# Where ScalarE issues layer 0's high-part rounding in the steady-state phase loop

A Trainium2 kernel in raw Bass, reviewed for correctness before it was run.

## The reference

~~~python
import numpy as np
import jax
import jax.numpy as jnp
def _softmax(x, axis=-1):
    return jax.nn.softmax(x, axis=axis)
def _gelu(x):
    return jax.nn.gelu(x, approximate=True)
def _silu(x):
    return jax.nn.silu(x)
def _sigmoid(x):
    return jax.nn.sigmoid(x)
def _layernorm(x, axis=-1, eps=1e-05):
    m = jnp.mean(x, axis=axis, keepdims=True)
    v = jnp.var(x, axis=axis, keepdims=True)
    return (x - m) / jnp.sqrt(v + eps)
def _scatter_add(tgt, idx, src, axis=0):
    return tgt.at[idx].add(src)
def _segment_sum(src, seg, n):
    return jax.ops.segment_sum(src, seg, n)
kernel_name = 'mk_dlrm_tower_d1_rec_r8_0ac960'
def setup_inputs(seed: int=0):
    np.random.seed(seed)
    _w = jnp.asarray
    def _rec_inputs():
        import jax
        import jax.numpy as jnp
        _tk = jax.random.key(seed)
        dense_ctx = jax.random.normal(jax.random.fold_in(_tk, 190), (512, 16), jnp.float32)
        ids = jnp.stack([jax.random.randint(jax.random.fold_in(_tk, 200 + f), (512,), 0, v, jnp.int32) for f, v in enumerate([125000, 1250, 12500, 1000, 1250, 1250, 1000, 1000, 12500, 1000, 12500, 12500, 125000, 12500, 1250, 125000, 12500, 1000, 12500, 125000, 1000, 12500, 12500, 1250, 125000, 12500, 1000, 1000, 12500, 1250, 1250, 125000, 1000, 125000, 12500, 125000, 1250, 1000, 125000])], axis=1)
        tbl_0 = 0.05 * jax.random.normal(jax.random.fold_in(_tk, 500 + 0), (125000, 16), jnp.float32)
        tbl_1 = 0.05 * jax.random.normal(jax.random.fold_in(_tk, 500 + 1), (1250, 16), jnp.float32)
        tbl_2 = 0.05 * jax.random.normal(jax.random.fold_in(_tk, 500 + 2), (12500, 16), jnp.float32)
        tbl_3 = 0.05 * jax.random.normal(jax.random.fold_in(_tk, 500 + 3), (1000, 16), jnp.float32)
        tbl_4 = 0.05 * jax.random.normal(jax.random.fold_in(_tk, 500 + 4), (1250, 16), jnp.float32)
        tbl_5 = 0.05 * jax.random.normal(jax.random.fold_in(_tk, 500 + 5), (1250, 16), jnp.float32)
        tbl_6 = 0.05 * jax.random.normal(jax.random.fold_in(_tk, 500 + 6), (1000, 16), jnp.float32)
        tbl_7 = 0.05 * jax.random.normal(jax.random.fold_in(_tk, 500 + 7), (1000, 16), jnp.float32)
        tbl_8 = 0.05 * jax.random.normal(jax.random.fold_in(_tk, 500 + 8), (12500, 16), jnp.float32)
        tbl_9 = 0.05 * jax.random.normal(jax.random.fold_in(_tk, 500 + 9), (1000, 16), jnp.float32)
        tbl_10 = 0.05 * jax.random.normal(jax.random.fold_in(_tk, 500 + 10), (12500, 16), jnp.float32)
        tbl_11 = 0.05 * jax.random.normal(jax.random.fold_in(_tk, 500 + 11), (12500, 16), jnp.float32)
        tbl_12 = 0.05 * jax.random.normal(jax.random.fold_in(_tk, 500 + 12), (125000, 16), jnp.float32)
        tbl_13 = 0.05 * jax.random.normal(jax.random.fold_in(_tk, 500 + 13), (12500, 16), jnp.float32)
        tbl_14 = 0.05 * jax.random.normal(jax.random.fold_in(_tk, 500 + 14), (1250, 16), jnp.float32)
        tbl_15 = 0.05 * jax.random.normal(jax.random.fold_in(_tk, 500 + 15), (125000, 16), jnp.float32)
        tbl_16 = 0.05 * jax.random.normal(jax.random.fold_in(_tk, 500 + 16), (12500, 16), jnp.float32)
        tbl_17 = 0.05 * jax.random.normal(jax.random.fold_in(_tk, 500 + 17), (1000, 16), jnp.float32)
        tbl_18 = 0.05 * jax.random.normal(jax.random.fold_in(_tk, 500 + 18), (12500, 16), jnp.float32)
        tbl_19 = 0.05 * jax.random.normal(jax.random.fold_in(_tk, 500 + 19), (125000, 16), jnp.float32)
        tbl_20 = 0.05 * jax.random.normal(jax.random.fold_in(_tk, 500 + 20), (1000, 16), jnp.float32)
        tbl_21 = 0.05 * jax.random.normal(jax.random.fold_in(_tk, 500 + 21), (12500, 16), jnp.float32)
        tbl_22 = 0.05 * jax.random.normal(jax.random.fold_in(_tk, 500 + 22), (12500, 16), jnp.float32)
        tbl_23 = 0.05 * jax.random.normal(jax.random.fold_in(_tk, 500 + 23), (1250, 16), jnp.float32)
        tbl_24 = 0.05 * jax.random.normal(jax.random.fold_in(_tk, 500 + 24), (125000, 16), jnp.float32)
        tbl_25 = 0.05 * jax.random.normal(jax.random.fold_in(_tk, 500 + 25), (12500, 16), jnp.float32)
        tbl_26 = 0.05 * jax.random.normal(jax.random.fold_in(_tk, 500 + 26), (1000, 16), jnp.float32)
        tbl_27 = 0.05 * jax.random.normal(jax.random.fold_in(_tk, 500 + 27), (1000, 16), jnp.float32)
        tbl_28 = 0.05 * jax.random.normal(jax.random.fold_in(_tk, 500 + 28), (12500, 16), jnp.float32)
        tbl_29 = 0.05 * jax.random.normal(jax.random.fold_in(_tk, 500 + 29), (1250, 16), jnp.float32)
        tbl_30 = 0.05 * jax.random.normal(jax.random.fold_in(_tk, 500 + 30), (1250, 16), jnp.float32)
        tbl_31 = 0.05 * jax.random.normal(jax.random.fold_in(_tk, 500 + 31), (125000, 16), jnp.float32)
        tbl_32 = 0.05 * jax.random.normal(jax.random.fold_in(_tk, 500 + 32), (1000, 16), jnp.float32)
        tbl_33 = 0.05 * jax.random.normal(jax.random.fold_in(_tk, 500 + 33), (125000, 16), jnp.float32)
        tbl_34 = 0.05 * jax.random.normal(jax.random.fold_in(_tk, 500 + 34), (12500, 16), jnp.float32)
        tbl_35 = 0.05 * jax.random.normal(jax.random.fold_in(_tk, 500 + 35), (125000, 16), jnp.float32)
        tbl_36 = 0.05 * jax.random.normal(jax.random.fold_in(_tk, 500 + 36), (1250, 16), jnp.float32)
        tbl_37 = 0.05 * jax.random.normal(jax.random.fold_in(_tk, 500 + 37), (1000, 16), jnp.float32)
        tbl_38 = 0.05 * jax.random.normal(jax.random.fold_in(_tk, 500 + 38), (125000, 16), jnp.float32)
        _rk = jax.random.fold_in(_tk, 7)
        W_top1 = 0.0606339 * jax.random.normal(jax.random.fold_in(_tk, 801), (272, 512), jnp.float32)
        W_top2 = 0.0441942 * jax.random.normal(jax.random.fold_in(_tk, 802), (512, 256), jnp.float32)
        W_top3 = 0.0625 * jax.random.normal(jax.random.fold_in(_tk, 803), (256, 1), jnp.float32)
        b_top1 = jnp.zeros((512,), jnp.float32)
        b_top2 = jnp.zeros((256,), jnp.float32)
        return (dense_ctx, ids, tbl_0, tbl_1, tbl_2, tbl_3, tbl_4, tbl_5, tbl_6, tbl_7, tbl_8, tbl_9, tbl_10, tbl_11, tbl_12, tbl_13, tbl_14, tbl_15, tbl_16, tbl_17, tbl_18, tbl_19, tbl_20, tbl_21, tbl_22, tbl_23, tbl_24, tbl_25, tbl_26, tbl_27, tbl_28, tbl_29, tbl_30, tbl_31, tbl_32, tbl_33, tbl_34, tbl_35, tbl_36, tbl_37, tbl_38, W_top1, b_top1, W_top2, b_top2, W_top3)
    dense_ctx, ids, tbl_0, tbl_1, tbl_2, tbl_3, tbl_4, tbl_5, tbl_6, tbl_7, tbl_8, tbl_9, tbl_10, tbl_11, tbl_12, tbl_13, tbl_14, tbl_15, tbl_16, tbl_17, tbl_18, tbl_19, tbl_20, tbl_21, tbl_22, tbl_23, tbl_24, tbl_25, tbl_26, tbl_27, tbl_28, tbl_29, tbl_30, tbl_31, tbl_32, tbl_33, tbl_34, tbl_35, tbl_36, tbl_37, tbl_38, W_top1, b_top1, W_top2, b_top2, W_top3 = _rec_inputs()
    def _L0_rec_setup():
        import jax, jax.numpy as jnp
        import numpy as np
        B, F0, D = (256, 39, 16)
        LAYER_SIZES = [128, 128, 128]
        key = jax.random.key(seed)
        ks = jax.random.split(key, 1 + 2 * len(LAYER_SIZES))
        inputs = jax.random.normal(ks[0], (B, F0, D), dtype=jnp.float32)
        out = {'inputs': inputs}
        field_nums = [F0]
        for i, size in enumerate(LAYER_SIZES):
            fk = field_nums[-1]
            fan_in = F0 * fk
            scale = np.sqrt(2.0 / (fan_in + size)).astype(np.float32)
            out[f'w{i}'] = jax.random.normal(ks[1 + 2 * i], (F0, fk, size), dtype=jnp.float32) * scale
            out[f'b{i}'] = jnp.zeros((size,), dtype=jnp.float32)
            field_nums.append(size // 2)
        return out
    _L0_rec_all = _L0_rec_setup()
    _L0_rec_in = {k: v for k, v in _L0_rec_all.items() if k in ('w0', 'w1', 'w2', 'b0', 'b1', 'b2')}
    del _L0_rec_all
    return {'dense_ctx': dense_ctx, 'ids': ids, 'tbl_0': tbl_0, 'tbl_1': tbl_1, 'tbl_2': tbl_2, 'tbl_3': tbl_3, 'tbl_4': tbl_4, 'tbl_5': tbl_5, 'tbl_6': tbl_6, 'tbl_7': tbl_7, 'tbl_8': tbl_8, 'tbl_9': tbl_9, 'tbl_10': tbl_10, 'tbl_11': tbl_11, 'tbl_12': tbl_12, 'tbl_13': tbl_13, 'tbl_14': tbl_14, 'tbl_15': tbl_15, 'tbl_16': tbl_16, 'tbl_17': tbl_17, 'tbl_18': tbl_18, 'tbl_19': tbl_19, 'tbl_20': tbl_20, 'tbl_21': tbl_21, 'tbl_22': tbl_22, 'tbl_23': tbl_23, 'tbl_24': tbl_24, 'tbl_25': tbl_25, 'tbl_26': tbl_26, 'tbl_27': tbl_27, 'tbl_28': tbl_28, 'tbl_29': tbl_29, 'tbl_30': tbl_30, 'tbl_31': tbl_31, 'tbl_32': tbl_32, 'tbl_33': tbl_33, 'tbl_34': tbl_34, 'tbl_35': tbl_35, 'tbl_36': tbl_36, 'tbl_37': tbl_37, 'tbl_38': tbl_38, 'W_top1': W_top1, 'b_top1': b_top1, 'W_top2': W_top2, 'b_top2': b_top2, 'W_top3': W_top3, 'L0_rec_w0': _L0_rec_in['w0'], 'L0_rec_w1': _L0_rec_in['w1'], 'L0_rec_w2': _L0_rec_in['w2'], 'L0_rec_b0': _L0_rec_in['b0'], 'L0_rec_b1': _L0_rec_in['b1'], 'L0_rec_b2': _L0_rec_in['b2']}
def reference(dense_ctx, ids, tbl_0, tbl_1, tbl_2, tbl_3, tbl_4, tbl_5, tbl_6, tbl_7, tbl_8, tbl_9, tbl_10, tbl_11, tbl_12, tbl_13, tbl_14, tbl_15, tbl_16, tbl_17, tbl_18, tbl_19, tbl_20, tbl_21, tbl_22, tbl_23, tbl_24, tbl_25, tbl_26, tbl_27, tbl_28, tbl_29, tbl_30, tbl_31, tbl_32, tbl_33, tbl_34, tbl_35, tbl_36, tbl_37, tbl_38, W_top1, b_top1, W_top2, b_top2, W_top3, L0_rec_w0, L0_rec_w1, L0_rec_w2, L0_rec_b0, L0_rec_b1, L0_rec_b2):
    import jax
    import jax.numpy as jnp
    def _L0_rec_ref(inputs, w0, w1, w2, b0, b1, b2):
        import jax, jax.numpy as jnp
        import numpy as np
        B, F0, D = (256, 39, 16)
        LAYER_SIZES = [128, 128, 128]
        x0 = inputs
        xk = inputs
        params = [(w0, b0), (w1, b1), (w2, b2)]
        n_layers = len(params)
        direct = []
        for idx, (W, b) in enumerate(params):
            z = jnp.einsum('bhd,bkd,hks->bsd', x0, xk, W) + b[None, :, None]
            z = jax.nn.relu(z)
            if idx != n_layers - 1:
                half = z.shape[1] // 2
                xk = z[:, :half, :]
                direct.append(z[:, half:, :])
            else:
                direct.append(z)
        logit = jnp.sum(jnp.concatenate(direct, axis=1), axis=-1)
        return logit
    e = jnp.stack([tbl_0[ids[:, 0]], tbl_1[ids[:, 1]], tbl_2[ids[:, 2]], tbl_3[ids[:, 3]], tbl_4[ids[:, 4]], tbl_5[ids[:, 5]], tbl_6[ids[:, 6]], tbl_7[ids[:, 7]], tbl_8[ids[:, 8]], tbl_9[ids[:, 9]], tbl_10[ids[:, 10]], tbl_11[ids[:, 11]], tbl_12[ids[:, 12]], tbl_13[ids[:, 13]], tbl_14[ids[:, 14]], tbl_15[ids[:, 15]], tbl_16[ids[:, 16]], tbl_17[ids[:, 17]], tbl_18[ids[:, 18]], tbl_19[ids[:, 19]], tbl_20[ids[:, 20]], tbl_21[ids[:, 21]], tbl_22[ids[:, 22]], tbl_23[ids[:, 23]], tbl_24[ids[:, 24]], tbl_25[ids[:, 25]], tbl_26[ids[:, 26]], tbl_27[ids[:, 27]], tbl_28[ids[:, 28]], tbl_29[ids[:, 29]], tbl_30[ids[:, 30]], tbl_31[ids[:, 31]], tbl_32[ids[:, 32]], tbl_33[ids[:, 33]], tbl_34[ids[:, 34]], tbl_35[ids[:, 35]], tbl_36[ids[:, 36]], tbl_37[ids[:, 37]], tbl_38[ids[:, 38]]], axis=1)
    z = _L0_rec_ref(e, L0_rec_w0, L0_rec_w1, L0_rec_w2, L0_rec_b0, L0_rec_b1, L0_rec_b2)
    z = z.reshape(z.shape[0], -1)
    h = jnp.concatenate([z, dense_ctx], axis=1)
    h = jnp.maximum(h @ W_top1 + b_top1, 0.0)
    h = jnp.maximum(h @ W_top2 + b_top2, 0.0)
    y = h @ W_top3
    return y
_drawn_inputs = setup_inputs
def setup_inputs(seed=0):
    import zlib
    import numpy as np
    out = dict(_drawn_inputs(seed))
    spreads = {'b_top1': (0.0, 2.0),
     'b_top2': (0.0, 2.0),
     'L0_rec_b0': (0.0, 0.34),
     'L0_rec_b1': (0.0, 0.545),
     'L0_rec_b2': (0.0, 0.8)}
    factors = {'tbl_0': 8.0,
     'tbl_1': 8.0,
     'tbl_2': 8.0,
     'tbl_3': 8.0,
     'tbl_4': 8.0,
     'tbl_5': 8.0,
     'tbl_6': 8.0,
     'tbl_7': 8.0,
     'tbl_8': 8.0,
     'tbl_9': 8.0,
     'tbl_10': 8.0,
     'tbl_11': 8.0,
     'tbl_12': 8.0,
     'tbl_13': 8.0,
     'tbl_14': 8.0,
     'tbl_15': 8.0,
     'tbl_16': 8.0,
     'tbl_17': 8.0,
     'tbl_18': 8.0,
     'tbl_19': 8.0,
     'tbl_20': 8.0,
     'tbl_21': 8.0,
     'tbl_22': 8.0,
     'tbl_23': 8.0,
     'tbl_24': 8.0,
     'tbl_25': 8.0,
     'tbl_26': 8.0,
     'tbl_27': 8.0,
     'tbl_28': 8.0,
     'tbl_29': 8.0,
     'tbl_30': 8.0,
     'tbl_31': 8.0,
     'tbl_32': 8.0,
     'tbl_33': 8.0,
     'tbl_34': 8.0,
     'tbl_35': 8.0,
     'tbl_36': 8.0,
     'tbl_37': 8.0,
     'tbl_38': 8.0,
     'L0_rec_w0': 8.0,
     'L0_rec_w1': 6.402,
     'L0_rec_w2': 4.94,
     'dense_ctx': 8.0}
    for name, (base, spread) in spreads.items():
        noise = np.random.default_rng([zlib.crc32(name.encode()), seed]).standard_normal(out[name].shape)
        drawn = base * np.exp(spread * noise) if base else spread * noise
        out[name] = jnp.asarray(drawn.astype(out[name].dtype))
    for name, factor in factors.items():
        out[name] = (out[name] * factor).astype(out[name].dtype)
    return out
~~~

## The kernel before

This version passed the check below.

~~~python
import concourse.bass as bass
from concourse import mybir
from contextlib import ExitStack
BATCH, FIELDS, DIM = 512, 39, 16
PART = 128
OUT = 128
KEEP = OUT // 2
SUB = 32
N = DIM * SUB
CHUNKS = BATCH // SUB
BY = PART // SUB
GATHERS = -(-FIELDS // BY)
ROT = FIELDS // 2 + 1
ROT_PER_TILE = PART // FIELDS
T0 = -(-ROT // ROT_PER_TILE)
TURN = FIELDS + 1
ROWS0 = ROT_PER_TILE * TURN
LAST0 = (ROT - (T0 - 1) * ROT_PER_TILE) * TURN
T1 = -(-FIELDS // 2)
SKEW = 11
LAST = T1 - 1
TIMES = 5
LINES = TIMES * FIELDS
GT = 2
G0 = -(-T0 // GT)
G1 = T1 // GT
GROUPS = {0: G0, 1: G1, 2: G1}
KIND = {0: "vwww", 1: "vwgvgwvgww", 2: "vgwvwggvww"}
TAKEN = {0: (1, 0, 2, 3), 1: (1, 0, 2, 3, 5, 4, 6, 8, 7, 9), 2: (2, 0, 1, 4, 3, 8, 5, 9, 6, 7)}
WHOLE_SLOTS = 4
RAW_SLOTS = 2
PART_SLOTS = {"v": 2, "g": 2}
LAG = 2
HALF_TILE_AT = 8
SECTION = 4
SECTIONS = T1 // SECTION
STORES = 2 * BY
FOLDS = 3
FIRST_ROWS, FIRST_KEPT = 11, 2
H1, H2, DENSE = 512, 256, 16
DENSE_AT = (0, 32, 64)
DENSE_ROWS = DENSE_AT[-1] + DENSE
def tiles_of(layer, g):
    return range(GT * g, min(T0 if layer == 0 else T1 - 1, GT * g + GT))
def groups_of(layer, kind):
    return [g for g in range(GROUPS[layer]) if KIND[layer][g] in kind]
def whole_tiles(layer):
    return [t for g in groups_of(layer, "w") for t in tiles_of(layer, g)]
def split_tiles(layer):
    return [t for g in groups_of(layer, "vg") for t in tiles_of(layer, g)]
def tower(nc, A, fields, out):
    fp32, fp32r, i32 = mybir.dt.float32, mybir.dt.float32r, mybir.dt.int32
    ALU, ACT = mybir.AluOpType, mybir.ActivationFunctionType
    RELU = ACT.Relu
    with ExitStack() as ctx:
        def sb(name, shape, dt=fp32):
            return ctx.enter_context(nc.sbuf_tensor(name, shape, dt))
        def bank(name):
            return ctx.enter_context(nc.psum_tensor(name, [PART, N], fp32))
        def sem(name):
            return ctx.enter_context(nc.semaphore(name))
        W = {n: len(whole_tiles(n)) for n in range(3)}
        P0, P1, P2 = (len(split_tiles(n)) for n in range(3))
        PARTS = P0 + P1 + P2 + 2
        w = [sb(f"w{n}", [PART, W[n], OUT]) for n in range(3)]
        w_high = sb("w_high", [PART, PARTS, OUT], fp32r)
        w_low = sb("w_low", [PART, PARTS, OUT], fp32r)
        wt3 = sb("wt3", [PART, H2 // PART])
        bias = sb("bias", [PART, 3])
        bt1 = sb("bt1", [PART, H1 // PART])
        bt2 = sb("bt2", [PART, H2 // PART])
        ident = sb("ident", [PART, PART])
        ids_all = sb("ids_all", [PART, CHUNKS, GATHERS], i32)
        base = sb("base", [PART, GATHERS], i32)
        rows_all = ids_all
        emb = [sb(f"emb{n}", [PART, GATHERS * DIM]) for n in range(2)]
        xt = sb("xt", [PART, 2, PART])
        rot = sb("rot", [PART, T0, N])
        rep = sb("rep", [ROWS0, N])
        bc = [sb(f"bc{n}", [PART, T1, N]) for n in range(2)]
        whole = sb("whole", [PART, WHOLE_SLOTS, GT, N])
        raw = sb("raw", [PART, RAW_SLOTS, GT, N])
        high = {k: sb(f"high_{k}", [PART, PART_SLOTS[k], GT, N], fp32r) for k in "vg"}
        low = {k: sb(f"low_{k}", [PART, PART_SLOTS[k], GT, N], fp32r) for k in "vg"}
        stack_raw = sb("stack_raw", [PART, N])
        stack = sb("stack", [PART, N], fp32r)
        direct01 = [sb(f"direct01_{n}", [PART, N]) for n in range(2)]
        direct2 = sb("direct2", [PART, N])
        halves = [sb(f"sum{n}", [PART, n * SUB]) for n in (8, 4, 2)]
        logits = sb("logits", [PART, 2, BATCH])
        dense = logits[:, :, :].rearrange("p a b -> p (a b)")[:, 0:BATCH // PART * DENSE_ROWS].rearrange("p (j r) -> p j r", r=DENSE_ROWS)
        dense_parts = sb("dense_parts", [DENSE_ROWS, BATCH], fp32r)
        rows = bc[1][:, :, :].rearrange("p a n -> p (a n)").rearrange("p (t s) -> p t s", s=OUT)
        to_split = rows[:, 0:PARTS, :]
        w0_rev = rows[:, PARTS:PARTS + T0, :]
        wt1 = bc[0][:, 0:2, :]
        wt1_dense = bc[0][0:DENSE_ROWS, 2, :].rearrange("p (a s) -> p a s", s=OUT)
        wt1_parts = w_high[0:DENSE_ROWS, 0:H1 // OUT, :]
        wt2 = bc[0][:, 3:5, :].rearrange("p a (b n) -> p (a b) n", n=H2)
        h1 = whole[:, 0:2].rearrange("p a b n -> p (a b) n")
        h2 = whole[:, 2]
        y = whole[0:1, 3, 0]
        z = [bank(f"z{n}") for n in range(3)]
        xk = [bank(f"xk{n}") for n in range(2)]
        left = bank("left")
        raw_bank = ctx.enter_context(nc.psum_tensor("raw_bank", [PART, GT, N], fp32))
        left0 = left[0:ROWS0, :]
        dense_bank = raw_bank[:, 0]
        h1_banks = (raw_bank[:, 0], left[:, :], raw_bank[:, 1], z[0][:, :])
        ids_in = sem("ids_in")
        w0_in = sem("w0_in")
        split_in = sem("split_in")
        w12_in = sem("w12_in")
        small_in = sem("small_in")
        small_top_in = sem("small_top_in")
        top_in = sem("top_in")
        ident_zero = sem("ident_zero")
        ident_ready = sem("ident_ready")
        w0_ready = sem("w0_ready")
        w_high_ready = sem("w_high_ready")
        w_low_ready = sem("w_low_ready")
        rows_ready = sem("rows_ready")
        gathered = [sem(f"gathered{n}") for n in range(2)]
        transposed = sem("transposed")
        xt_ready = sem("xt_ready")
        stored = sem("stored")
        rep_in = sem("rep_in")
        left_ready = sem("left_ready")
        rot_first = sem("rot_first")
        rot_rest = sem("rot_rest")
        bc_in = [[sem(f"bc_in{b}_{n}") for n in range(SECTIONS)] for b in range(2)]
        whole_ready = sem("whole_ready")
        whole_free = sem("whole_free")
        raw_ready = {k: sem(f"raw_ready_{k}") for k in "vg"}
        high_ready = {k: sem(f"high_ready_{k}") for k in "vg"}
        low_ready = {k: sem(f"low_ready_{k}") for k in "vg"}
        parts_free = {k: sem(f"parts_free_{k}") for k in "vg"}
        stack_ready = sem("stack_ready")
        stack_high = sem("stack_high")
        stack_low = sem("stack_low")
        stack_free = sem("stack_free")
        x_ready = [sem(f"x_ready{n}") for n in range(2)]
        d_ready = [sem(f"d_ready{n}") for n in range(3)]
        d_free01 = sem("d_free01")
        d_free2 = sem("d_free2")
        folded = sem("folded")
        dense_zero = sem("dense_zero")
        dense_in = sem("dense_in")
        dense_t = sem("dense_t")
        dense_high = sem("dense_high")
        top_high = sem("top_high")
        top_parts = sem("top_parts")
        dense_ready = sem("dense_ready")
        h1_done = sem("h1_done")
        h1_ready = sem("h1_ready")
        h2_done = sem("h2_done")
        h2_ready = sem("h2_ready")
        y_done = sem("y_done")
        y_ready = sem("y_ready")
        written = sem("written")
        block = ctx.enter_context(nc.Block())
        CHUNK_ROWS = LINES * N
        ROWS = (ROWS0, PART, PART)
        PHASES = range(1, CHUNKS)
        IN = range(CHUNKS)
        STEPS = [(0, 0), (1, 0), (0, 1), (2, 0), (0, 2), (1, 1)]
        STEPS += [(layer, p + 2 - layer) for p in PHASES for layer in range(3) if p + 2 - layer in IN]
        EACH = [(layer, c, g) for layer, c in STEPS for g in range(GROUPS[layer])]
        NO = {k: {x: n for n, x in enumerate(x for x in EACH if KIND[x[0]][x[2]] == k)} for k in "wvg"}
        WHOLE_NO = NO["w"]
        STACK_NO = {x: n for n, x in enumerate(x for x in STEPS if x[0])}
        FOLDED = [("01", 0), ("01", 1)]
        FOLDED += [x for p in range(1, CHUNKS + 1) for x in (("2", p - 1), ("01", p + 1)) if x[1] in IN]
        FOLD_NO = {x: n for n, x in enumerate(FOLDED)}
        PART_AT = {(layer, t): n for n, (layer, t) in enumerate((m, t) for m in range(3) for t in split_tiles(m))}
        WHOLE_AT = {(m, t): n for m in range(3) for n, t in enumerate(whole_tiles(m))}
        def wholes_to(layer, c):
            return max(WHOLE_NO[layer, c, h] for h in groups_of(layer, "w")) + 1
        def multiplied(engine, layer, c, g):
            for kind, ready in (("w", whole_ready), ("v", raw_ready["v"]), ("g", raw_ready["g"])):
                done = [NO[kind][layer, c, h] for h in groups_of(layer, kind) if h <= g]
                if done:
                    engine.wait_ge(ready, max(done) + 1)
        def turn_bank(c):
            return z[1] if c == 3 else z[2]
        def layer0_read(engine, c):
            multiplied(engine, 0, c, G0 - 1)
        def store_rows(queue, c, part):
            at, turns, again = c * CHUNK_ROWS, GATHERS * N, FIELDS * N
            first, width = (0, PART) if part == 0 else (PART // DIM, (GATHERS - PART // DIM) * DIM)
            for f in range(BY):
                if part and f == BY - 1:
                    width = (FIELDS - f * GATHERS - first) * DIM
                queue.dma_start(bass.AP(fields.tensor, at + f * turns + first * N, [[SUB, width], [again, TIMES], [1, SUB]]),
                                xt[0:width, part, None, f * SUB:(f + 1) * SUB].to_broadcast([width, TIMES, SUB])).then_inc(stored, 16)
        @block.sync
        def _(sp):
            sp.dma_start(ids_all[:, :, :], A["ids"]).then_inc(ids_in, 16)
            sp.dma_start(w[0][0:ROWS0, :, :], A["w0_whole"].rearrange("(t p) s -> p t s", p=ROWS0)).then_inc(w0_in, 16)
            sp.dma_start(to_split[0:ROWS0, 0:P0, :], A["w0_split"].rearrange("(t p) s -> p t s", p=ROWS0)).then_inc(w0_in, 16)
            sp.dma_start(w0_rev[0:ROWS0, :, :], A["w0_rev"].rearrange("(t p) s -> p t s", p=ROWS0)).then_inc(w0_in, 16)
            sp.dma_start(to_split[:, P0:PARTS, :], A["w12_split"].rearrange("(t p) s -> p t s", p=PART)).then_inc(split_in, 16)
            for layer in (1, 2):
                sp.dma_start(w[layer][:, :, :], A[f"w{layer}_whole"].rearrange("(t p) s -> p t s", p=PART)).then_inc(w12_in, 16)
            def store(c):
                sp.wait_ge(xt_ready, 2 * (c + 1))
                store_rows(sp, c, 0)
                if c:
                    store_rows(sp, c, 1)
                sp.wait_ge(stored, (c + 1) * 16 * STORES)
            def load_rotations(c):
                at = c * CHUNK_ROWS
                if c > 1:
                    sp.wait_ge(left_ready, c - 1)
                elif c:
                    layer0_read(sp, 0)
                for r in range(ROT_PER_TILE):
                    src = bass.AP(fields.tensor, at, [[N, TURN], [1, N]])
                    sp.dma_start(rep[r * TURN:(r + 1) * TURN, :], src).then_inc(rep_in, 16)
                if c > 1:
                    layer0_read(sp, c - 1)
                for first, last, arrived in ((0, GT, rot_first), (GT, T0, rot_rest)):
                    src = bass.AP(fields.tensor, at + first * ROT_PER_TILE * N, [[N, PART], [ROT_PER_TILE * N, last - first], [1, N]])
                    sp.dma_start(rot[:, first:last, :], src).then_inc(arrived, 16)
            def load_broadcasts(c, sections=range(SECTIONS)):
                at, b = c * CHUNK_ROWS, c % 2
                if c == 1:
                    sp.wait_ge(w0_ready, 2)
                    sp.wait_ge(w_high_ready, 2)
                    sp.wait_ge(w_low_ready, 2)
                for n in sections:
                    first, end = SECTION * n, min(LAST, SECTION * (n + 1))
                    if c >= 2:
                        multiplied(sp, 2, c - 2, (end - 1) // GT)
                    src = bass.AP(fields.tensor, at + (SKEW * first % FIELDS) * N, [[N, PART], [SKEW * N, end - first], [1, N]])
                    sp.dma_start(bc[b][:, first:end, :], src).then_inc(bc_in[b][n], 16)
                if SECTIONS - 1 not in sections:
                    return
                if c >= 2:
                    sp.wait_ge(stack_ready, STACK_NO[2, c - 2] + 1)
                for half in range(2):
                    src = bass.AP(fields.tensor, at + (SKEW * LAST % FIELDS) * N, [[N, KEEP], [1, N]])
                    sp.dma_start(bc[b][half * KEEP:(half + 1) * KEEP, LAST, :], src).then_inc(bc_in[b][SECTIONS - 1], 16)
            store(0)
            load_rotations(0)
            load_broadcasts(0, range(2))
            store(1)
            load_broadcasts(0, range(2, SECTIONS))
            load_rotations(1)
            load_broadcasts(1)
            store(2)
            load_rotations(2)
            for c in range(3, CHUNKS + 1):
                if c in IN:
                    store(c)
                    load_rotations(c)
                load_broadcasts(c - 1)
            multiplied(sp, 2, CHUNKS - 2, G1 - 1)
            sp.wait_ge(stack_ready, STACK_NO[2, CHUNKS - 2] + 1)
            sp.dma_start(wt1[:, :, :], A["W_top1"][0:2 * OUT, :].rearrange("(t p) n -> p t n", p=PART)).then_inc(top_in, 16)
            for row in DENSE_AT:
                sp.dma_start(wt1_dense[row:row + DENSE, :, :], A["W_top1"][2 * OUT:2 * OUT + DENSE, :].rearrange("p (a s) -> p a s", s=OUT)).then_inc(top_in, 16)
            sp.dma_start(wt2[:, :, :], A["W_top2"].rearrange("(t p) n -> p t n", p=PART)).then_inc(top_in, 16)
            sp.wait_ge(y_ready, 1)
            sp.dma_start(out.rearrange("(a b) c -> a (b c)", a=1), y).then_inc(written, 16)
            sp.wait_ge(written, 16)
        @block.gpsimd
        def _(pool):
            pool.memset(dense[:, :, :], 0.0).then_inc(dense_zero, 1)
            pool.memset(ident[:, :], 0.0).then_inc(ident_zero, 1)
            pool.wait_ge(ident_zero, 1)
            pool.affine_select(out=ident[:, :], in_=ident[:, :], compare_op=ALU.not_equal, fill=1.0,
                               base=0, pattern=[[-1, PART]], channel_multiplier=1).then_inc(ident_ready, 1)
            pool.wait_ge(ids_in, 32)
            pool.tensor_tensor(rows_all[:, :, :], ids_all[:, :, :], base[:, None, :].to_broadcast([PART, CHUNKS, GATHERS]), ALU.add).then_inc(rows_ready, 1)
            pool.wait_ge(rows_ready, 1)
            def gather(c, columns=range(GATHERS)):
                if c >= 2:
                    pool.wait_ge(transposed, c - 1)
                for j in columns:
                    pool.indirect_dma_start(emb[c % 2][:, j * DIM:(j + 1) * DIM], None, A["tables"],
                                            bass.IndirectOffsetOnAxis(rows_all[:, c, j:j + 1], 0)).then_inc(gathered[c % 2], 16)
            def stack_part(layer, c):
                pool.wait_ge(stack_high, STACK_NO[layer, c] + 1)
                pool.tensor_tensor(stack[0:KEEP, :], stack_raw[0:KEEP, :], stack[0:KEEP, :], ALU.subtract).then_inc(stack_low, 1)
            def low_part(layer, c, i):
                k, m = NO["g"][layer, c, groups_of(layer, "g")[i]], ROWS[layer]
                pool.wait_ge(high_ready["g"], k + 1)
                pool.tensor_tensor(low["g"][0:m, k % PART_SLOTS["g"]], raw[0:m, k % RAW_SLOTS], high["g"][0:m, k % PART_SLOTS["g"]], ALU.subtract).then_inc(low_ready["g"], 1)
            def sums(n, src, column, c, read, read_to):
                width = N // 2
                pool.tensor_tensor(halves[0][:, :], src[:, 0:width], src[:, width:2 * width], ALU.add).then_inc(read, 1)
                pool.wait_ge(read, read_to)
                pool.tensor_tensor(halves[1][:, :], halves[0][:, 0:width // 2], halves[0][:, width // 2:width], ALU.add).then_inc(folded, 1)
                pool.wait_ge(folded, n + 1)
                pool.tensor_tensor(halves[2][:, :], halves[1][:, 0:width // 4], halves[1][:, width // 4:width // 2], ALU.add).then_inc(folded, 1)
                pool.wait_ge(folded, n + 2)
                pool.tensor_tensor(logits[:, column, c * SUB:(c + 1) * SUB], halves[2][:, 0:SUB], halves[2][:, SUB:2 * SUB], ALU.add).then_inc(folded, 1)
            def fold01(c):
                pool.wait_ge(d_ready[0], c + 1)
                pool.wait_ge(d_ready[1], c + 1)
                sums(FOLDS * FOLD_NO["01", c], direct01[c % 2], 0, c, d_free01, c + 1)
            def fold2(c):
                pool.wait_ge(d_ready[2], c + 1)
                sums(FOLDS * FOLD_NO["2", c], direct2, 1, c, d_free2, c + 1)
            for c in range(3):
                gather(c)
            low_part(1, 0, 0)
            gather(3, range(0, 2))
            low_part(1, 0, 1)
            gather(3, range(2, 4))
            low_part(1, 0, 2)
            stack_part(1, 0)
            gather(3, range(4, 6))
            low_part(2, 0, 0)
            gather(3, range(6, GATHERS))
            low_part(2, 0, 1)
            low_part(2, 0, 2)
            fold01(0)
            stack_part(2, 0)
            gather(4, range(0, 3))
            low_part(1, 1, 0)
            gather(4, range(3, 6))
            low_part(1, 1, 1)
            low_part(1, 1, 2)
            stack_part(1, 1)
            gather(4, range(6, GATHERS))
            fold01(1)
            for p in range(1, CHUNKS + 1):
                more, third, second = p + 4 in IN, p + 1 in IN, p in IN
                if more:
                    gather(p + 4, range(0, 2))
                fold2(p - 1)
                if third:
                    low_part(1, p + 1, 0)
                if more:
                    gather(p + 4, range(2, 5))
                if third:
                    low_part(1, p + 1, 1)
                    low_part(1, p + 1, 2)
                    stack_part(1, p + 1)
                if more:
                    gather(p + 4, range(5, 6))
                if second:
                    low_part(2, p, 0)
                if more:
                    gather(p + 4, range(6, 8))
                if second:
                    low_part(2, p, 1)
                    low_part(2, p, 2)
                if more:
                    gather(p + 4, range(8, GATHERS))
                if third:
                    fold01(p + 1)
                if second:
                    stack_part(2, p)
        @block.scalar
        def _(act):
            act.dma_start(base[:, :], A["base"]).then_inc(ids_in, 16)
            for layer in range(3):
                act.dma_start(bias[:, layer:layer + 1], A[f"L0_rec_b{layer}"].rearrange("(s a) -> s a", a=1)).then_inc(small_in, 16)
            act.wait_ge(dense_zero, 1)
            for row in DENSE_AT:
                act.dma_start(dense[:, :, row:row + DENSE], A["dense_ctx"].rearrange("(j p) c -> p j c", p=PART)).then_inc(dense_in, 16)
            with nc.allow_non_contiguous_dma(reason="small columns"):
                act.dma_start(wt3[:, :], A["W_top3"].rearrange("(t p) n -> p (t n)", p=PART)).then_inc(small_top_in, 16)
                act.dma_start(bt1[:, :], A["b_top1"].rearrange("(t p) -> p t", p=PART)).then_inc(small_top_in, 16)
                act.dma_start(bt2[:, :], A["b_top2"].rearrange("(t p) -> p t", p=PART)).then_inc(small_top_in, 16)
            def turned(c):
                act.wait_ge(transposed, c + 1)
                if c:
                    act.wait_ge(stored, c * 16 * STORES)
                rest = GATHERS * DIM - PART
                turn = turn_bank(c)
                act.activation(xt[:, 0, :], turn[:, 0:PART], ACT.Copy).then_inc(xt_ready, 1)
                act.activation(xt[0:rest, 1, :], turn[0:rest, PART:2 * PART], ACT.Copy).then_inc(xt_ready, 1)
            def left_factor(c):
                act.wait_ge(rep_in, (c + 1) * 16 * ROT_PER_TILE)
                layer0_read(act, c - 1)
                act.activation(left0, rep[:, :], ACT.Copy).then_inc(left_ready, 1)
            def high_parts(layer, c, first=0, end=GATHERS):
                for g in groups_of(layer, "vg")[first:end]:
                    kind = KIND[layer][g]
                    k, m, slots = NO[kind][layer, c, g], ROWS[layer], PART_SLOTS[kind]
                    src = raw_bank[0:m] if kind == "v" else raw[0:m, k % RAW_SLOTS]
                    act.wait_ge(raw_ready[kind], k + 1)
                    if k >= slots:
                        act.wait_ge(parts_free[kind], k + 1 - slots)
                    act.activation(high[kind][0:m, k % slots], src, ACT.Copy).then_inc(high_ready[kind], 1)
            def stack_part(layer, c):
                n = STACK_NO[layer, c]
                act.wait_ge(stack_ready, n + 1)
                if n:
                    act.wait_ge(stack_free, n)
                act.activation(stack[:, :], stack_raw[:, :], ACT.Copy).then_inc(stack_high, 1)
            def kept(layer):
                for half in range(2):
                    act.activation(xk[layer][half * KEEP:(half + 1) * KEEP, :], z[layer][0:KEEP, :], RELU, bias=bias[0:KEEP, layer:layer + 1]).then_inc(x_ready[layer], 1)
            def layer0_out(c):
                act.wait_ge(whole_free, wholes_to(0, c))
                if c >= 2:
                    act.wait_ge(d_free01, c - 1)
                if not c:
                    kept(0)
                act.activation(direct01[c % 2][0:KEEP, :], z[0][KEEP:OUT, :], RELU, bias=bias[KEEP:OUT, 0:1]).then_inc(d_ready[0], 1)
                if c:
                    multiplied(act, 1, c - 1, G1 - 1)
                    kept(0)
            def layer1_direct(c):
                act.wait_ge(stack_free, STACK_NO[1, c] + 1)
                if c >= 2:
                    act.wait_ge(d_free01, c - 1)
                act.activation(direct01[c % 2][KEEP:OUT, :], z[1][KEEP:OUT, :], RELU, bias=bias[KEEP:OUT, 1:2]).then_inc(d_ready[1], 1)
            def layer1_kept(c):
                if c:
                    multiplied(act, 2, c - 1, G1 - 1)
                kept(1)
            def layer2_out(c):
                act.wait_ge(stack_free, STACK_NO[2, c] + 1)
                if c:
                    act.wait_ge(d_free2, c)
                act.activation(direct2[:, :], z[2][:, :], RELU, bias=bias[:, 2:3]).then_inc(d_ready[2], 1)
            act.wait_ge(small_in, 48)
            act.wait_ge(dense_t, 1)
            act.activation(dense_parts[:, :], dense_bank[0:DENSE_ROWS, :], ACT.Copy).then_inc(dense_high, 1)
            act.wait_ge(w0_ready, 2)
            act.activation(w_high[0:ROWS0, 0:P0, :], to_split[0:ROWS0, 0:P0, :], ACT.Copy).then_inc(w_high_ready, 1)
            act.wait_ge(split_in, 16)
            act.activation(w_high[:, P0:PARTS, :], to_split[:, P0:PARTS, :], ACT.Copy).then_inc(w_high_ready, 1)
            turned(0)
            act.wait_ge(xt_ready, 2)
            store_rows(act, 0, 1)
            turned(1)
            high_parts(0, 0)
            layer0_out(0)
            high_parts(1, 0)
            stack_part(1, 0)
            left_factor(1)
            layer1_direct(0)
            layer1_kept(0)
            high_parts(0, 1)
            turned(2)
            high_parts(2, 0, 0, 2)
            layer0_out(1)
            high_parts(2, 0, 2)
            stack_part(2, 0)
            left_factor(2)
            high_parts(0, 2)
            turned(3)
            high_parts(1, 1)
            stack_part(1, 1)
            left_factor(3)
            layer0_out(2)
            for p in range(1, CHUNKS + 1):
                if p == 1:
                    layer1_direct(1)
                    layer1_kept(1)
                if p == CHUNKS:
                    act.wait_ge(top_in, 80)
                    act.wait_ge(stack_free, STACK_NO[1, CHUNKS - 1] + 1)
                    act.activation(wt1_parts, wt1_dense, ACT.Copy).then_inc(top_high, 1)
                layer2_out(p - 1)
                if p + 2 in IN:
                    high_parts(0, p + 2)
                if p + 1 in IN:
                    high_parts(1, p + 1, 0, 3)
                if p + 3 in IN:
                    turned(p + 3)
                if p + 1 in IN:
                    high_parts(1, p + 1, 3)
                    stack_part(1, p + 1)
                if p in IN:
                    high_parts(2, p, 0, 2)
                if p + 2 in IN:
                    layer0_out(p + 2)
                if p in IN:
                    high_parts(2, p, 2, 5)
                if p + 1 in IN:
                    layer1_direct(p + 1)
                if p in IN:
                    high_parts(2, p, 5)
                if p + 3 in IN:
                    left_factor(p + 3)
                if p in IN:
                    stack_part(2, p)
                if p + 1 in IN:
                    layer1_kept(p + 1)
            act.wait_ge(small_top_in, 48)
            act.wait_ge(whole_free, len(WHOLE_NO))
            for m in range(H1 // PART):
                act.wait_ge(h1_done, m + 1)
                act.activation(h1[:, m, :], h1_banks[m], RELU, bias=bt1[:, m:m + 1]).then_inc(h1_ready, 1)
            for m in range(H2 // PART):
                act.wait_ge(h2_done, m + 1)
                act.activation(h2[:, m, :], z[1 + m][:, :], RELU, bias=bt2[:, m:m + 1]).then_inc(h2_ready, 1)
            act.wait_ge(y_done, 1)
            act.activation(y, xk[0][0:1, :], ACT.Copy).then_inc(y_ready, 1)
        @block.vector
        def _(dve):
            dve.wait_ge(w0_in, 48)
            nc.vector.tensor_tensor(w[0][0:ROWS0, :, :], w[0][0:ROWS0, :, :], w0_rev[0:ROWS0, 0:W[0], :], ALU.add).then_inc(w0_ready, 1)
            nc.vector.tensor_tensor(to_split[0:ROWS0, 0:P0, :], to_split[0:ROWS0, 0:P0, :], w0_rev[0:ROWS0, W[0]:T0, :], ALU.add).then_inc(w0_ready, 1)
            dve.wait_ge(w_high_ready, 1)
            dve.wait_ge(w0_ready, 2)
            nc.vector.tensor_tensor(w_low[0:ROWS0, 0:P0, :], to_split[0:ROWS0, 0:P0, :], w_high[0:ROWS0, 0:P0, :], ALU.subtract).then_inc(w_low_ready, 1)
            dve.wait_ge(split_in, 16)
            dve.wait_ge(w_high_ready, 2)
            nc.vector.tensor_tensor(w_low[:, P0:PARTS, :], to_split[:, P0:PARTS, :], w_high[:, P0:PARTS, :], ALU.subtract).then_inc(w_low_ready, 1)
            lower = slice(DENSE_AT[1], DENSE_AT[1] + DENSE)
            dve.wait_ge(dense_high, 1)
            nc.vector.tensor_tensor(dense_parts[lower, :], dense_bank[lower, :], dense_parts[lower, :], ALU.subtract).then_inc(dense_ready, 1)
            pending = []
            def low_part(layer, c, g):
                k, m, slots = NO["v"][layer, c, g], ROWS[layer], PART_SLOTS["v"]
                dve.wait_ge(high_ready["v"], k + 1)
                nc.vector.tensor_tensor(low["v"][0:m, k % slots], raw_bank[0:m], high["v"][0:m, k % slots], ALU.subtract).then_inc(low_ready["v"], 1)
            def lows(age):
                for x in pending:
                    x[0] += 1
                while pending and pending[0][0] >= age:
                    low_part(*pending.pop(0)[1])
            def product(layer, c, g, left, right):
                m = ROWS[layer]
                if KIND[layer][g] == "v":
                    k = NO["v"][layer, c, g]
                    if k:
                        dve.wait_ge(low_ready["v"], k)
                    else:
                        dve.wait_ge(dense_ready, 1)
                    nc.vector.tensor_tensor(raw_bank[0:m], left, right, ALU.mult).then_inc(raw_ready["v"], 1)
                    pending.append([-1, (layer, c, g)])
                elif KIND[layer][g] == "g":
                    k = NO["g"][layer, c, g]
                    if k >= RAW_SLOTS:
                        dve.wait_ge(low_ready["g"], k + 1 - RAW_SLOTS)
                    nc.vector.tensor_tensor(raw[0:m, k % RAW_SLOTS], left, right, ALU.mult).then_inc(raw_ready["g"], 1)
                else:
                    n = WHOLE_NO[layer, c, g]
                    if n >= WHOLE_SLOTS:
                        dve.wait_ge(whole_free, n + 1 - WHOLE_SLOTS)
                    tiles = tiles_of(layer, g)
                    rows = LAST0 if layer == 0 and T0 - 1 in tiles else m
                    nc.vector.tensor_tensor(whole[0:rows, n % WHOLE_SLOTS, 0:len(tiles)], left, right, ALU.mult).then_inc(whole_ready, 1)
            def layer0(c):
                if c:
                    dve.wait_ge(left_ready, c)
                else:
                    dve.wait_ge(rep_in, 16 * ROT_PER_TILE)
                left = left0 if c else rep
                dve.wait_ge(rot_first, (c + 1) * 16)
                for g in range(G0):
                    if g == 1:
                        dve.wait_ge(rot_rest, (c + 1) * 16)
                    tiles = tiles_of(0, g)
                    m = LAST0 if T0 - 1 in tiles else ROWS0
                    product(0, c, g, rot[0:m, tiles[0]:tiles[-1] + 1, :], left[0:m, None, :].to_broadcast([m, len(tiles), N]))
                    lows(LAG)
            def half_tile(layer, c):
                b, n = c % 2, STACK_NO[layer, c]
                if layer == 1:
                    dve.wait_ge(bc_in[b][SECTIONS - 1], (c // 2 + 1) * 48)
                if n:
                    dve.wait_ge(stack_low, n)
                nc.vector.tensor_tensor(stack_raw[:, :], bc[b][:, LAST, :], xk[layer - 1][:, :], ALU.mult).then_inc(stack_ready, 1)
                lows(LAG)
            def fields_layer(layer, c):
                b, x = c % 2, xk[layer - 1]
                dve.wait_ge(x_ready[layer - 1], 2 * (c + 1))
                for g in range(G1):
                    if g == HALF_TILE_AT:
                        half_tile(layer, c)
                    if layer == 1 and g % (SECTION // GT) == 0:
                        n = g // (SECTION // GT)
                        dve.wait_ge(bc_in[b][n], (c // 2 + 1) * (16 if n < SECTIONS - 1 else 48))
                    tiles = tiles_of(layer, g)
                    product(layer, c, g, bc[b][:, tiles[0]:tiles[-1] + 1, :], x[:, None, :].to_broadcast([PART, len(tiles), N]))
                    lows(LAG)
            for layer, c in STEPS:
                if layer:
                    fields_layer(layer, c)
                else:
                    layer0(c)
            lows(-2)
            dve.wait_ge(top_high, 1)
            lower = slice(DENSE_AT[2], DENSE_AT[2] + DENSE)
            nc.vector.tensor_tensor(wt1_parts[lower, :, :], wt1_dense[lower, :, :], wt1_parts[lower, :, :], ALU.subtract).then_inc(top_parts, 1)
        @block.tensor
        def _(pe):
            def transposes(c):
                pe.wait_ge(gathered[c % 2], (c // 2 + 1) * 16 * GATHERS)
                if c:
                    pe.wait_ge(xt_ready, 2 * c)
                if c == 3:
                    pe.wait_ge(x_ready[1], 2)
                    pe.wait_ge(d_ready[1], 1)
                elif c > 3:
                    pe.wait_ge(d_ready[2], c - 3)
                turn = turn_bank(c)
                nc.tensor.transpose(turn[:, 0:PART], emb[c % 2][:, 0:PART], ident[:, :])
                rest = GATHERS * DIM - PART
                nc.tensor.transpose(turn[0:rest, PART:2 * PART], emb[c % 2][:, PART:PART + rest], ident[:, :]).then_inc(transposed, 1)
            def split_group(layer, c, g):
                kind, m = KIND[layer][g], ROWS[layer]
                k, slots = NO[kind][layer, c, g], PART_SLOTS[kind]
                pe.wait_ge(low_ready[kind], k + 1)
                for u, t in enumerate(tiles_of(layer, g)):
                    n, out_z = PART_AT[layer, t], z[layer][:, :]
                    first = t == GT * TAKEN[layer][0]
                    nc.tensor.matmul(out_z, w_high[0:m, n, :], high[kind][0:m, k % slots, u], start=first, stop=False)
                    nc.tensor.matmul(out_z, w_low[0:m, n, :], high[kind][0:m, k % slots, u], start=False, stop=False)
                    ins = nc.tensor.matmul(out_z, w_high[0:m, n, :], low[kind][0:m, k % slots, u], start=False, stop=False)
                ins.then_inc(parts_free[kind], 1)
            def whole_group(layer, c, g):
                k = WHOLE_NO[layer, c, g]
                pe.wait_ge(whole_ready, k + 1)
                for u, t in enumerate(tiles_of(layer, g)):
                    m = LAST0 if layer == 0 and t == T0 - 1 else ROWS[layer]
                    ins = nc.tensor.matmul(z[layer][:, :], w[layer][0:m, WHOLE_AT[layer, t], :], whole[0:m, k % WHOLE_SLOTS, u],
                                           start=(t == GT * TAKEN[layer][0]), stop=(layer == 0 and t == T0 - 1))
                ins.then_inc(whole_free, 1)
            def stacked(layer, c):
                n = PARTS - 3 + layer
                pe.wait_ge(stack_low, STACK_NO[layer, c] + 1)
                nc.tensor.matmul(z[layer][:, :], w_high[:, n, :], stack[:, :], start=False, stop=False)
                nc.tensor.matmul(z[layer][:, :], w_low[:, n, :], stack[:, :], start=False, stop=True).then_inc(stack_free, 1)
            def keep_busy(times):
                for _ in range(times):
                    nc.tensor.matmul(z[1][:, :], ident[:, :], w[1][:, 0:N // OUT, :], start=True, stop=True)
            def one_layer(layer, c):
                if c:
                    pe.wait_ge(d_ready[layer], c)
                    if layer < 2:
                        pe.wait_ge(x_ready[layer], 2 * c)
                if (layer, c) == (1, 1):
                    pe.wait_ge(xt_ready, 8)
                if layer == 2:
                    pe.wait_ge(xt_ready, 2 * min(CHUNKS, c + 4) if c else 6)
                for g in TAKEN[layer]:
                    if KIND[layer][g] == "w":
                        whole_group(layer, c, g)
                    else:
                        split_group(layer, c, g)
                    if (layer, c, g) == (0, 0, TAKEN[0][0]):
                        transposes(1)
                if layer:
                    stacked(layer, c)
            pe.wait_ge(ident_ready, 1)
            pe.wait_ge(dense_in, 48)
            for j in range(BATCH // PART):
                ins = nc.tensor.transpose(dense_bank[0:DENSE_ROWS, j * PART:(j + 1) * PART], dense[:, j, :], ident[:, :])
            ins.then_inc(dense_t, 1)
            transposes(0)
            pe.wait_ge(w0_ready, 2)
            pe.wait_ge(w12_in, 32)
            pe.wait_ge(w_low_ready, 2)
            pe.wait_ge(dense_ready, 1)
            keep_busy(FIRST_ROWS)
            for layer, c in STEPS:
                one_layer(layer, c)
                if layer == 0 and c == 0:
                    keep_busy(FIRST_KEPT)
                if layer and c == 0:
                    transposes(layer + 1)
                if layer == 0 and c >= 3 and c + 1 in IN:
                    transposes(c + 1)
            pe.wait_ge(top_in, 80)
            pe.wait_ge(top_parts, 1)
            pe.wait_ge(xt_ready, 2 * CHUNKS)
            pe.wait_ge(x_ready[0], 2 * CHUNKS)
            pe.wait_ge(d_ready[0], CHUNKS)
            for m in range(H1 // PART):
                nc.tensor.matmul(h1_banks[m], wt1_parts[:, m, :], dense_parts[:, :], start=True, stop=False)
            for at, width, last in ((0, BATCH - SUB, False), (BATCH - SUB, SUB, True)):
                pe.wait_ge(folded, FOLDS * (FOLD_NO["2", CHUNKS - 1 if last else CHUNKS - 2] + 1))
                if not last:
                    pe.wait_ge(folded, FOLDS * (FOLD_NO["01", CHUNKS - 1] + 1))
                for m in range(H1 // PART):
                    for t in range(2):
                        ins = nc.tensor.matmul(h1_banks[m][:, at:at + width], wt1[:, t, m * PART:(m + 1) * PART], logits[:, t, at:at + width],
                                               start=False, stop=(last and t == 1))
                    if last:
                        ins.then_inc(h1_done, 1)
            pe.wait_ge(x_ready[1], 2 * CHUNKS)
            pe.wait_ge(d_ready[1], CHUNKS)
            pe.wait_ge(d_ready[2], CHUNKS)
            for t in range(H1 // PART):
                pe.wait_ge(h1_ready, t + 1)
                for m in range(H2 // PART):
                    ins = nc.tensor.matmul(z[1 + m][:, :], wt2[:, t, m * PART:(m + 1) * PART], h1[:, t, :], start=(t == 0), stop=(t == H1 // PART - 1))
                    if t == H1 // PART - 1:
                        ins.then_inc(h2_done, 1)
            multiplied(pe, 1, CHUNKS - 1, G1 - 1)
            for t in range(H2 // PART):
                pe.wait_ge(h2_ready, t + 1)
                ins = nc.tensor.matmul(xk[0][0:1, :], wt3[:, t:t + 1], h2[:, t, :], start=(t == 0), stop=(t == H2 // PART - 1))
            ins.then_inc(y_done, 1)
def kernel(**inputs):
    import numpy as _np
    import concourse.bacc as _bacc
    from concourse import mybir as _mybir
    from concourse.bass_utils import run_bass_kernel_spmd as _run
    nc = _bacc.Bacc("TRN2", target_bir_lowering=False, num_devices=1, dynamic_dma_scratch_size=8192)
    given = {k: _np.ascontiguousarray(v) for k, v in inputs.items()
             if k not in ("L0_rec_w0", "L0_rec_w1", "L0_rec_w2", "ids") and not k.startswith("tbl_")}
    tables = [_np.asarray(inputs[f"tbl_{f}"]) for f in range(FIELDS)]
    given["tables"] = _np.concatenate(tables, axis=0)
    starts = [0]
    for t in tables:
        starts.append(starts[-1] + t.shape[0])
    ids = _np.zeros((BY * GATHERS, BATCH), _np.int32)
    ids[0:FIELDS] = _np.asarray(inputs["ids"]).T
    given["ids"] = _np.ascontiguousarray(ids.reshape(BY, GATHERS, CHUNKS, SUB).transpose(0, 3, 2, 1).reshape(PART, CHUNKS, GATHERS))
    base = _np.zeros(BY * GATHERS, _np.int32)
    base[0:FIELDS] = starts[0:FIELDS]
    given["base"] = _np.repeat(base.reshape(BY, GATHERS), SUB, axis=0)
    w0 = _np.asarray(inputs["L0_rec_w0"])
    r, i = _np.arange(ROT)[:, None], _np.arange(FIELDS)[None, :]
    j = (i + r) % FIELDS
    fwd, rev = _np.zeros((2, T0 * ROT_PER_TILE, TURN, OUT), w0.dtype)
    fwd[0:ROT, 0:FIELDS] = w0[i + 0 * r, j]
    rev[1:ROT, 0:FIELDS] = w0[j, i + 0 * r][1:]
    fwd, rev = fwd.reshape(T0, ROWS0, OUT), rev.reshape(T0, ROWS0, OUT)
    given["w0_whole"] = _np.ascontiguousarray(fwd[whole_tiles(0)].reshape(-1, OUT))
    given["w0_split"] = _np.ascontiguousarray(fwd[split_tiles(0)].reshape(-1, OUT))
    given["w0_rev"] = _np.ascontiguousarray(rev[whole_tiles(0) + split_tiles(0)].reshape(-1, OUT))
    t, p = _np.arange(T1)[:, None], _np.arange(PART)[None, :]
    p = _np.where(t == LAST, p % KEEP, p)
    field, channel = (SKEW * t + p) % FIELDS, p % KEEP
    w1, w2 = (_np.asarray(inputs[f"L0_rec_w{n}"])[field, channel] for n in (1, 2))
    given["w1_whole"] = _np.ascontiguousarray(w1[whole_tiles(1)].reshape(-1, OUT))
    given["w2_whole"] = _np.ascontiguousarray(w2[whole_tiles(2)].reshape(-1, OUT))
    given["w12_split"] = _np.concatenate([w1[split_tiles(1)], w2[split_tiles(2)], w1[[LAST]], w2[[LAST]]]).reshape(-1, OUT)
    arrays, aps = {}, {}
    for name, a in given.items():
        arrays["in_" + name] = a
        aps[name] = nc.dram_tensor("in_" + name, a.shape, _mybir.dt.from_np(a.dtype), kind="ExternalInput").ap()
    fields = nc.dram_tensor("fields", (CHUNKS * LINES * N,), _mybir.dt.float32).ap()
    out = nc.dram_tensor("out_y", (BATCH, 1), _mybir.dt.float32, kind="ExternalOutput").ap()
    tower(nc, aps, fields, out)
    result = _run(nc, [arrays], core_ids=[0])
    return result.results[0]["out_y"]
~~~

## The change

The kernel splits some product tiles into an fp32r high part, made by ScalarE, and an fp32r low part, made by VectorE or GpSimd, so that TensorE can multiply them as three fp32r matmuls. The change has ScalarE issue `high_parts(0, p + 2)` at the head of each phase, ahead of the layer 1 and layer 2 output activations. Layer 0's "v" product in `raw_bank` is then rounded as soon as VectorE has written it. VectorE's low part, and the matmuls that need it, can follow sooner.

~~~diff
--- before.py
+++ after.py
@@ -451,8 +451,10 @@
             stack_part(1, 1)
             left_factor(3)
             layer0_out(2)
             for p in range(1, CHUNKS + 1):
+                if p + 2 in IN:
+                    high_parts(0, p + 2)
                 if p == 1:
                     layer1_direct(1)
                     layer1_kept(1)
                 if p == CHUNKS:
~~~

## The check

The check is the build for the chip, then a run in the instruction-level simulator with its race detector on. The run must end, and the outputs must be finite and agree with the reference within bounds. The ways it can end:

A. it passes
B. a data race: two accesses to the same memory (SBUF, PSUM or DRAM) that nothing orders, a PSUM bank conflict among them
C. a semaphore race: a wait that different increments can meet, or an increment or clear that is not ordered with a wait and can change what the wait sees
D. deadlock or hang: instructions wait on each other for ever, whether the build finds the cycle, the simulator stops, or the run times out
E. NaN or inf turns up in an output or on the way
F. wrong values: finite, but they differ from the reference by more than the check allows
G. a read of memory that was never written or still holds another tile's data, or an access out of bounds
H. the build refuses the kernel: no space, an operand or instruction that the hardware rules do not allow, or a check of the builder such as low-precision accumulation
I. the chip stops the program with an error

## The review, before the run

**What the diff leaves in place.** Two lines are added at the top of `for p in range(1, CHUNKS + 1)` and none are removed. The older `if p + 2 in IN: high_parts(0, p + 2)` after `layer2_out(p - 1)` still stands. For p = 1..13 ScalarE therefore runs the same `high_parts(0, p + 2)` twice.

**Does the early call hang?** It needs VectorE's product (0, p+2, 0).
- That product follows (2, p-1), or (1, 1) when p = 1.
- It waits for `left_ready` >= p+2, which `left_factor(p + 2)` supplied in the preceding phase, or in the prologue for p = 1.
- Its `low_ready["v"]` wait depends on high parts already issued.
- TensorE's (2, p-1) waits for `d_ready[2]` >= p-1, given in phase p-1, and for `xt_ready`, given by `turned(p + 2)`.
- `parts_free["v"]` >= k-1 refers to a group in an earlier step.

Nothing here needs the `layer1_direct(1)` or `layer2_out(p - 1)` that now comes later. The early call on its own is safe.

**Counts on `high_ready["v"]`.** The "v" groups per step are 1, 3, 1, 3, 1, 3 over the first six entries of STEPS, so (0, 3, 0) has k = 12 and slot 0.
- The first call raises `high_ready["v"]` to 13, and the second raises it to 14.
- VectorE's `low_part(0, 3, 0)` waits for 13, which the first call meets.
- The next group, (1, 2, 0) with k = 13, waits for 14, which the duplicate meets before its own high part exists.
- The excess grows by one per phase up to 13, so afterwards this wait no longer orders a `low_part` after its own high part.

**`high["v"]`, slot 0 at p = 1.**
- Writer: the second ScalarE activation. Its waits, `raw_ready` >= 13 and `parts_free` >= 11, are already true.
- Readers: VectorE's `low_part` (`raw_bank[0:m]` minus `high["v"]`), and TensorE's `split_group(0, 3, 0)`, which waits only for `low_ready["v"]` >= 13.
- Neither reader waits for the second activation. The activation waits for neither reader; it would need `parts_free` >= 13. Write against read is unordered on both engines.

**`raw_bank`.** The second activation reads it.
- VectorE's next "v" product, (1, 2, 0), overwrites it after `low_ready["v"]` >= 13. That wait follows from the first activation only.
- No other wait on the path helps. `x_ready[0]` >= 6 comes from `layer0_out(2)`, before the loop. The `bc_in` waits come from DMAs that do not depend on ScalarE's second call.
- Timing is close as well. With LAG = 2, `low_part` follows two more 1024-element products, while ScalarE runs only a few 512-element activations (four at p = 1, one at p >= 2) between its two calls. `low_part` and the duplicate can read the same PSUM banks and partitions together. The Trainium skill's page "PSUM — Partial Sum Buffer" counts such read-against-read overlap between engines as a collision.

**Later phases.** With the surplus, `low_part(k)` may read a slot before ScalarE fills it, so values could go wrong too. The unordered accesses come earlier.

**Checked and safe.**
- The "g" semaphores and buffers are untouched, because layer 0 has no "g" group (`"vwww"`).
- `parts_free`, `raw_ready`, `low_ready` and `whole_free` counts are unchanged.
- Surplus increments cannot starve a `wait_ge`, so no hang follows from them.
- `high_ready["v"]` is raised by ScalarE alone, in order, so which increment reaches a value is fixed. This is a miscount more than a semaphore race.
- Shapes, dtypes and allocations are unchanged. The duplicate reads initialised data.

**Least trusted place:** the second `high_parts(0, p + 2)`, after `layer2_out(p - 1)`, against VectorE's `low_part` and TensorE's `split_group`.

Chances: A 2%, B 90%, C 3%, D 2%, E 0.5%, F 1.5%, G 0.5%, H 0.3%, I 0.2%.

Forecast: B.

## The result

The version failed with a data race.

~~~text
PsumBankConflict: PSUM bank conflict (core 0): Activation READ(raw_bank) and the earlier DVE WRITE(raw_bank) both use PSUM bank 6, partitions 0-31, and nothing orders them: the earlier instruction is DVE instruction #68 and engine Activation is only synchronized with DVE instructions through #63. Two engines may not access one 2048-byte PSUM bank within the same 32-partition quadrant at the same time, reads included and whether or not their bytes overlap (here partitions 0-127 on DVE and 0-119 on Activation): the bank is one single-ported RAM per partition and the hardware does not arbitrate. On trn2 the NEFF runs to completion and NRT reports TRAINIUM_NC_ERROR_TYPE_PSUM_COLLISION (NRT_EXEC_COMPLETED_WITH_ERR, code 1004), a colliding read can return corrupted data and a colliding Activation or DVE write is mostly dropped; measured for every pairing of a PE write, an Activation read or write and a DVE read or write in one block, clean across quadrants and across banks. Order the two with a semaphore wait, or put them on different banks. (neuron-cc's scheduler fences such pairs, in a pass concourse does not run; Tile serializes the accesses to each PSUM bank.)
Prior Instruction I-3132 : DVE TensorTensor wait:S[low_ready_v]>=13 out=[dt.float32@raw_bank_set:[[1024, 128], [1, 1024]]] in=[dt.float32@bc0_set:[[10240, 128], [1, 1024]], dt.float32@xk0_set:[[512, 128], [0, 2], [1, 512]]] op=AluOpType.mult  update:S[raw_ready_v]++1
Current Instruction I-1914 : ACT Activation wait:S[parts_free_v]>=11 out=[dt.float32r@high_v_set:[[2048, 120], [1, 1024]]] in=[dt.float32@raw_bank_set:[[1024, 120], [1, 1024]], 0, 1, 0] func=ActivationFunctionType.Copy  update:S[high_ready_v]++1
~~~

## The repair

A later version passed the same check. Against the failing version:

~~~diff
--- before.py
+++ after.py
@@ -462,8 +462,6 @@
                     act.wait_ge(stack_free, STACK_NO[1, CHUNKS - 1] + 1)
                     act.activation(wt1_parts, wt1_dense, ACT.Copy).then_inc(top_high, 1)
                 layer2_out(p - 1)
-                if p + 2 in IN:
-                    high_parts(0, p + 2)
                 if p + 1 in IN:
                     high_parts(1, p + 1, 0, 3)
                 if p + 3 in IN:
~~~

## Why

**The fault.** The change adds `if p + 2 in IN:` / `high_parts(0, p + 2)` at the head of ScalarE's phase loop and keeps the identical pair after `layer2_out(p - 1)`. For p = 1 to 13 one layer 0 "v" product is therefore rounded twice and `high_ready["v"]` rises twice. The rest of the kernel assumes one rounding per product.

**Which trip the message shows.** Before the loop, STEPS gives 1, 3, 1, 3, 1 and 3 "v" groups, 12 in all. So (0, 3, 0) has k = 12.
- The reported activation waits `parts_free_v>=11`, which is k + 1 - 2, and covers 120 partitions, which is ROWS0. It is a high part of (0, 3, 0), in trip p = 1.
- The reported VectorE product waits `low_ready_v>=13` and reads `bc0` and `xk0`. It is k = 13, (1, 2, 0).

VectorE's instruction numbers agree. Five set-up instructions plus steps of 5, 14, 5, 14, 5 and 14 make 62. Product (0, 3, 0) is then #63, its `low_part` is #66 after two more products, and product (1, 2, 0) is #68.

**Order of events.**
1. #63 writes `raw_bank` and raises `raw_ready["v"]` to 13.
2. The first call rounds it and raises `high_ready["v"]` to 13.
3. #66 passes on 13 and raises `low_ready["v"]` to 13.
4. #68 passes on that and overwrites `raw_bank`.
5. The second call reads `raw_bank` again. Its waits, `raw_ready` >= 13 and `parts_free` >= 11, reach VectorE only through #63, as the message says.

The reported activation must be the second call. The first is the 13th increment of `high_ready["v"]`, and #66 and #68 both depend on it.

ScalarE's waits between the two calls, in `layer1_direct(1)`, `layer1_kept(1)` and `layer2_out(0)`, concern earlier steps. They add no knowledge of #68.

**The repair.** Both deleted lines are the old call, so nothing in the repair is unrelated. One rounding per product remains, and each increment of `high_ready["v"]` again stands for one product. The chain from #63 through the high part and #66 to #68 then covers every ScalarE read of (0, 3, 0). This is a cure and not a silenced check: the surplus reader is gone and no wait was altered. The passing run also shows that the early call on its own passes this check. The fault lay in having both calls.

**What stays open.** One message is shown. The duplicate's write to `high["v"]` slot 0 is also unordered with #66 and with TensorE's `split_group(0, 3, 0)`, and the surplus count weakens later `low_part` waits. Both follow from the code, but no run shows them. The message says that nothing orders the two accesses, not that they overlapped in time.

## On a chip

Yes, harm is possible: the Trainium skill's page "PSUM — Partial Sum Buffer" says that two engines on one bank and quadrant at once raise an error status, that colliding reads mostly return wrong data, and that a write which collides only with a read landed intact. By the code, even without an overlap in time, the late rounding can put the data of (1, 2, 0) into the `high["v"]` slot while the matmuls of (0, 3, 0) still need it. Neither was run on a chip.

## The review in hindsight

The forecast was right. The deciding step was to read the diff as an addition, "The older `if p + 2 in IN: high_parts(0, p + 2)` after `layer2_out(p - 1)` still stands", and then to ask what orders the second call. The review gave the exact pair of the message: "VectorE's next "v" product, (1, 2, 0), overwrites it after `low_ready["v"]` >= 13. That wait follows from the first activation only."

One flaw lies in the timing. The review said "ScalarE runs only a few 512-element activations" between its two calls and held that `low_part` and the duplicate can read the same PSUM banks together. It left out that `layer1_direct(1)` waits for `stack_free` of step (1, 1), so TensorE can hold ScalarE there. In the run, the message gives the write of product #68 as the earlier access and the duplicate's read as the later one. The conclusion did not depend on this, because the missing order is the same for #66 and #68.

## What to carry to other kernels

When a diff moves a call to another place, check that the old call is gone. A second call adds an increment as well as a second read and write. For a duplicated instruction, ask what makes the next writer of its source, and the readers and next writer of its target, wait for the duplicate itself and not just for the first copy. Its own waits, on counters that only rise, were met once for the given product; they stay met and order nothing new. In PSUM this includes reads, since a bank and quadrant shared by two engines without an order is a conflict even when both only read.
